# A change to a kernel

A Trainium2 kernel in Tile for eight cores. Each change is traced through the code before it is run; then its result is given, and at the end why.

## The inputs

From the reference program:

~~~python
kernel_name = 'mk_adaln_d1_jaxref_r4_60af2d'
~~~

The reference program's inputs, by name, type and shape, before any split over the cores:

~~~text
L0_attn_x: bfloat16 [4, 2048, 256]
L0_attn_Wq: bfloat16 [256, 256]
L0_attn_Wk: bfloat16 [256, 256]
L0_attn_Wv: bfloat16 [256, 256]
L0_attn_Wo: bfloat16 [256, 256]
L0_attn_bo: bfloat16 [256]
L0_attn_proj: bfloat16 [16, 64, 16]
L0_ffn_router_prob: bfloat16 [4, 512, 4]
L0_ffn_norm_w: bfloat16 [256]
L0_ffn_norm_b: bfloat16 [256]
L0_ffn_q_w: bfloat16 [256, 256]
L0_ffn_q_b: bfloat16 [256]
L0_ffn_k_w: bfloat16 [256, 256]
L0_ffn_k_b: bfloat16 [256]
L0_ffn_v_w: bfloat16 [256, 256]
L0_ffn_v_b: bfloat16 [256]
L0_ffn_o_w: bfloat16 [256, 256]
L0_ffn_o_b: bfloat16 [256]
L0_c: bfloat16 [4, 256]
L0_wmod: bfloat16 [256, 1536]
~~~

## The kernel

This version passes the check below.

~~~python
import numpy as np
import ml_dtypes
import concourse.bass as bass
from concourse import mybir
from concourse.libnrt import (
    TRN2_NUM_CORES_PER_NODE,
    PhysicalAddress,
    get_dma_mask_from_physical,
    logical_to_physical_core_id,
)
BF = mybir.dt.bfloat16
F32 = mybir.dt.float32
ALU = mybir.AluOpType
ACTF = mybir.ActivationFunctionType
AX = mybir.AxisListType
ET = mybir.EngineType
GAMMA = 0.7
EPS_F = 1e-6
EPS_LN = 1e-5
QBLOCKS = [(0, 512), (512, 256), (768, 256)]
def input_shard_spec():
    return {
        "L0_attn_x": (("core_a", "core_b"), "hbm", None),
        "L0_c": (("core_a", "core_b"), None),
    }
def _const_bf16():
    ident = np.eye(128, dtype=np.float32)
    ind = np.zeros((128, 1024), np.float32)
    for h in range(16):
        ind[h, h * 64:(h + 1) * 64] = -1.0
        ind[16 + h, h * 64:(h + 1) * 64] = -1.0
    ind8 = np.zeros((128, 8), np.float32)
    for h in range(8):
        ind8[h * 16:(h + 1) * 16, h] = 0.5
    m2 = np.zeros((128, 34), np.float32)
    m2[0:64, 0:16] = 1.0
    m2[64:128, 16:32] = 1.0
    m2[0:64, 32] = 1.0
    m2[64:128, 33] = 1.0
    return np.concatenate([ident, ind, ind8, m2], axis=1).astype(ml_dtypes.bfloat16)
def _const_f32():
    p = np.arange(128)
    out = np.zeros((8, 128, 15 + 512), np.float32)
    within = np.where(p < 32, p, np.where((p >= 64) & (p < 96), p - 32, 10000))
    main = (within < 64)
    for r in range(8):
        for seg in range(2):
            m = 256 >> (2 * (r % 2) + seg)
            for c in range(2):
                out[r, :, seg * 2 + c] = (c * 128 + p) < m
            for pair in range(4):
                out[r, :, 4 + seg * 4 + pair] = (pair * 64 + within) < m
            out[r, :, 15 + seg * 256:15 + (seg + 1) * 256] = (np.arange(256) < m)[None, :]
        out[r, :, 12] = main
        out[r, :, 13] = np.where(main, -3.0e38, 0.0)
        out[r, :, 14] = np.where(main, GAMMA, -2.0 * GAMMA)
    return out
def _phys(rank_logical, node_id_4):
    return logical_to_physical_core_id(rank_logical, node_id_4, trn_type="TRN2")
def _engines(src, dst, count):
    free = get_dma_mask_from_physical(src, dst)
    mine = [e for e in range(16) if free >> e & 1][:count]
    return sum(1 << e for e in mine), len(mine)
def kernel(tc, ins, outs):
    nc = tc.nc
    out = outs[0]
    node = TRN2_NUM_CORES_PER_NODE
    cb_t = nc.inline_tensor(_const_bf16(), name="cst_b")
    cf_t = nc.inline_tensor(_const_f32(), name="cst_f")
    IN = {k.replace("L0_", ""): v for k, v in ins.items()}
    NB = len(QBLOCKS)
    with (
        tc.sbuf_pool(name="sb", bufs=1) as sb,
        tc.sbuf_pool(name="wk", bufs=2) as wk,
        tc.psum_pool(name="ps", bufs=2) as ps,
    ):
        KVloc = sb.tile([128, 8, 33], F32, name="KVloc")
        KVrem = sb.tile([128, 8, 33], F32, name="KVrem")
        KL = [sb.tile([128, 4, 512], BF, name=f"KL{g}") for g in range(2)]
        KR = [sb.tile([128, 4, 512], BF, name=f"KR{g}") for g in range(2)]
        VL = [sb.tile([128, 4, 8, 64], BF, name=f"VL{g}") for g in range(2)]
        VR = [sb.tile([128, 4, 8, 64], BF, name=f"VR{g}") for g in range(2)]
        OUTS = [sb.tile([128, n // 128, 256], BF, name=f"OUT{j}") for j, (_, n) in enumerate(QBLOCKS)]
        OREC = [nc.dram_tensor(f"orec{j}", [8, n // 128, 128, 256], BF) for j, (_, n) in enumerate(QBLOCKS)]
        coll = tc.collective(
            replica_groups=[list(range(8))],
            shared_outs=[KVrem[:]] + [t[:] for t in KR + VR + OREC],
            sems=3 + NB,
        )
        with coll as cc:
            s_kv, s_g0, s_g1 = cc.sems[:3]
            s_out = cc.sems[3:]
            def big(name="big"):
                return ps.tile([128, 1024], F32, tag="big", name=name)
            def mm(name="mm"):
                return ps.tile([128, 512], F32, tag="mm", name=name)
            def mmb(name="mmb"):
                return ps.tile([128, 512], BF, tag="mm", name=name)
            def acc(name="acc"):
                return ps.tile([128, 512], F32, tag="acc", name=name)
            nc.scalar.preload_act_table_set("natural_log_exp_and_others")
            X = sb.tile([128, 8, 256], BF, name="X")
            xv = IN["attn_x"][0].rearrange("(t p) d -> p t d", p=128)
            CBI = sb.tile([128, 128], BF, name="CBI")
            CB = sb.tile([128, 1066], BF, name="CB")
            CF = sb.tile([128, 527], F32, name="CF")
            WN = {}
            def load_w(eng, key):
                t = sb.tile([128, 2, 256], BF, name="wn_" + key)
                eng.dma_start(out=t[:], in_=IN[key].rearrange("(c p) d -> p c d", p=128))
                WN[key] = t
            nc.sync.dma_start(out=X[:, 0:4, :], in_=xv[:, 0:4, :])
            cT = sb.tile([128, 2], BF, name="cT")
            nc.scalar.dma_start(out=cT[:], in_=IN["c"][0].rearrange("(k p) -> p k", p=128))
            nc.scalar.dma_start(out=X[:, 4:8, :], in_=xv[:, 4:8, :])
            nc.sync.dma_start(out=CBI[:], in_=cb_t[:, 0:128])
            load_w(nc.sync, "attn_Wk")
            WM = sb.tile([128, 2, 1536], BF, name="WM")
            wmv = IN["wmod"].rearrange("(k p) n -> p k n", p=128)
            PJ = sb.tile([128, 8, 16], BF, name="PJ")
            nc.scalar.dma_start(
                out=PJ[:],
                in_=IN["attn_proj"].rearrange("h m d -> (h m) d").rearrange("(j p) d -> p j d", p=128),
            )
            nc.sync.dma_start(out=WM[:, :, 0:512], in_=wmv[:, :, 0:512])
            nc.sync.dma_start(out=CB[:], in_=cb_t[:, 128:1194])
            load_w(nc.sync, "attn_Wv")
            load_w(nc.sync, "attn_Wq")
            nc.sync.dma_start(out=WM[:, :, 512:1536], in_=wmv[:, :, 512:1536])
            load_w(nc.sync, "attn_Wo")
            pid = nc.sync.partition_id()
            nc.sync.dma_start(out=CF[:], in_=cf_t[bass.ds(pid, 1), :, :].rearrange("o p f -> (o p) f"))
            BO = sb.tile([128, 256], BF, name="BO")
            OB = sb.tile([128, 256], BF, name="OB")
            nc.sync.dma_start(out=BO[:], in_=IN["attn_bo"][:].unsqueeze(0).to_broadcast([128, 256]))
            NWC = sb.tile([128, 2], BF, name="NWC")
            NBC = sb.tile([128, 2], BF, name="NBC")
            nc.sync.dma_start(out=NWC[:], in_=IN["ffn_norm_w"].rearrange("(k p) -> p k", p=128))
            nc.sync.dma_start(out=NBC[:], in_=IN["ffn_norm_b"].rearrange("(k p) -> p k", p=128))
            for key in ("ffn_k_w", "ffn_q_w", "ffn_v_w", "ffn_o_w"):
                load_w(nc.sync, key)
            nc.sync.dma_start(out=OB[:], in_=IN["ffn_o_b"][:].unsqueeze(0).to_broadcast([128, 256]))
            QBb = sb.tile([128, 4], BF, name="QBb")
            VBb = sb.tile([128, 4], BF, name="VBb")
            nc.gpsimd.memset(VBb[:], 0.0)
            qbv = IN["ffn_q_b"].rearrange("(r a d) -> a d r", a=2, d=32)
            vbv = IN["ffn_v_b"].rearrange("(r a d) -> a d r", a=2, d=32)
            for a in range(2):
                for du in range(2):
                    nc.sync.dma_start(out=QBb[a * 64 + du * 32:a * 64 + du * 32 + 32, :], in_=qbv[a])
                nc.sync.dma_start(out=VBb[a * 64:a * 64 + 32, :], in_=vbv[a])
            ident = CBI[:]
            IND = CB[:, 0:1024]
            IND8 = CB[:, 1024:1032]
            M2 = CB[:, 1032:1066]
            qlim = CF[:, 13:14]
            coef = CF[:, 14:15]
            PJN = sb.tile([128, 2, 4, 128], BF, name="PJN")
            nc.vector.memset(PJN[:], 0.0)
            epsT = sb.tile([128, 1], F32, name="epsT")
            nc.vector.memset(epsT[:], EPS_LN)
            ones_b = sb.tile([128, 128], BF, name="ones_b")
            nc.gpsimd.memset(ones_b[:], 1.0)
            ST = {}
            for nm in ("K", "Q"):
                ST[nm] = sb.tile([128, 1024], BF, name="ST" + nm)
                nc.vector.memset(ST[nm][:], 0.0)
            V1 = sb.tile([128, 8, 8, 33], BF, name="V1")
            nc.gpsimd.memset(V1[:, :, :, 32:33], 1.0)
            PJv = PJ[:].rearrange("p (c j) d -> p c j d", c=2)
            for j in range(4):
                for a in range(2):
                    nc.gpsimd.tensor_copy(
                        out=PJN[a * 64:a * 64 + 64, :, j, (2 * j + a) * 16:(2 * j + a) * 16 + 16],
                        in_=PJv[a * 64:a * 64 + 64, :, j, :],
                    )
            e0 = sb.tile([128, 2], F32, name="e0")
            sil = sb.tile([128, 2], BF, name="sil")
            nc.scalar.activation(e0[:], cT[:], ACTF.Exp, scale=-1.0)
            nc.vector.tensor_scalar(e0[:], e0[:], 1.0, None, ALU.add)
            nc.vector.reciprocal(e0[:], e0[:])
            nc.vector.tensor_tensor(sil[:], cT[:], e0[:], ALU.mult)
            WT = {}
            def wtrans(key):
                tp = mmb("tr_w")
                for ic in range(2):
                    for oc in range(2):
                        nc.tensor.transpose(
                            tp[:, ic * 256 + oc * 128:ic * 256 + (oc + 1) * 128],
                            WN[key][:, oc, ic * 128:(ic + 1) * 128], ident,
                        )
                return tp
            def wplain(key):
                tp = wtrans(key)
                t = sb.tile([128, 2, 256], BF, name="wt_" + key)
                nc.scalar.copy(t[:].rearrange("p a b -> p (a b)"), tp[:])
                WT[key] = t
            st6 = sb.tile([128, 8, 6], F32, name="st6")
            mv = sb.tile([128, 8, 2], F32, name="mv")
            rs = sb.tile([128, 8], F32, name="rs")
            xh = sb.tile([128, 8, 256], BF, name="xh", tag="xh")
            hT = [sb.tile([128, 1024], BF, name=f"hT{c}") for c in range(2)]
            def rstd(dst, var):
                nc.scalar.activation(dst, var, ACTF.Ln, bias=epsT[:])
                nc.scalar.activation(dst, dst, ACTF.Exp, scale=-0.5)
            MC = sb.tile([128, 4], F32, name="MC")
            def mod_cols():
                mc = mm("modc")
                for i in range(4):
                    for k in range(2):
                        nc.tensor.matmul(
                            mc[:, i:i + 1], WM[:, k, i * 128:(i + 1) * 128], sil[:, k:k + 1],
                            start=(k == 0), stop=(k == 1),
                        )
                nc.vector.tensor_copy(out=MC[:, 0:2], in_=mc[:, 0:2])
                nc.vector.tensor_scalar(MC[:, 2:4], mc[:, 2:4], 1.0, None, ALU.add)
            def ln1(g):
                for t in range(4 * g, 4 * g + 4):
                    nc.vector.bn_stats(st6[:, t, :], X[:, t, :])
                    nc.vector.bn_aggr(mv[:, t, :], st6[:, t, :])
                rstd(rs[:, 4 * g:4 * g + 4], mv[:, 4 * g:4 * g + 4, 1])
                for t in range(4 * g, 4 * g + 4):
                    nc.vector.tensor_scalar(
                        xh[:, t, :], X[:, t, :], mv[:, t, 0:1], rs[:, t:t + 1], ALU.subtract, ALU.mult
                    )
                if g == 0:
                    mod_cols()
                for c in range(2):
                    tp = mmb("tr_h")
                    for i in range(4):
                        nc.tensor.transpose(
                            tp[:, i * 128:(i + 1) * 128], xh[:, 4 * g + i, c * 128:(c + 1) * 128], ident
                        )
                    nc.scalar.activation(
                        hT[c][:, g * 512:(g + 1) * 512], tp[:], ACTF.Identity,
                        bias=MC[:, c:c + 1], scale=MC[:, 2 + c:3 + c],
                    )
            wplain("attn_Wk")
            ln1(0)
            ln1(1)
            PD = [sb.tile([128, 512], BF, name=f"PD{c}") for c in range(2)]
            for c in range(2):
                tp = mmb("tr_p")
                for j in range(4):
                    nc.tensor.transpose(tp[:, j * 128:(j + 1) * 128], PJN[:, c, j, :], ident)
                nc.scalar.copy(PD[c][:], tp[:])
            MX = {n: sb.tile([128, 8, 16], F32, name="MX" + n) for n in "KQ"}
            FT = {n: [sb.tile([128, 1024], BF, name=f"FT{n}{c}") for c in range(2)] for n in "KQ"}
            SQ = {n: [sb.tile([128, 1024], BF, name=f"SQ{n}{c}", tag=f"SQ{c}") for c in range(2)] for n in "KQ"}
            NN = {n: sb.tile([128, 8, 16], F32, name="NN" + n) for n in "KQ"}
            def proj_T(n, g):
                w = WT["attn_W" + n.lower()]
                sl = slice(g * 512, (g + 1) * 512)
                for c in range(2):
                    p = acc("pT") if n == "K" else mm("pT")
                    for ic in range(2):
                        nc.tensor.matmul(
                            p[:], w[:, ic, c * 128:(c + 1) * 128], hT[ic][:, sl],
                            start=(ic == 0), stop=(ic == 1),
                        )
                    nc.scalar.activation(FT[n][c][:, sl], p[:], ACTF.Copy, scale=0.25)
                    if n == "K":
                        nc.gpsimd.tensor_tensor(SQ[n][c][:, sl], FT[n][c][:, sl], FT[n][c][:, sl], ALU.mult)
                    else:
                        nc.scalar.activation(SQ[n][c][:, sl], p[:], ACTF.Square, scale=0.25)
                nn = mm("nn")
                for i in range(4):
                    t = 4 * g + i
                    for c in range(2):
                        nc.tensor.matmul(
                            nn[:, i * 16 + c * 8:i * 16 + c * 8 + 8],
                            SQ[n][c][:, t * 128:(t + 1) * 128], IND8, start=True, stop=True,
                        )
                nc.scalar.copy(NN[n][:, 4 * g:4 * g + 4, :], nn[:, 0:64].rearrange("p (t h) -> p t h", h=16))
            def pass1(n, t):
                b = big("xw1")
                for c in range(2):
                    nc.tensor.matmul(
                        b[:, c * 512:(c + 1) * 512], FT[n][c][:, t * 128:(t + 1) * 128], PD[c][:],
                        start=True, stop=True,
                    )
                nc.vector.tensor_reduce(
                    MX[n][:, t, :], b[:].rearrange("p (h m) -> p h m", m=64), AX.X, ALU.max
                )
            def shift(n, g):
                sh = wk.tile([128, 4, 16], F32, name="sh")
                shb = wk.tile([128, 4, 32], BF, name="shb")
                nc.gpsimd.tensor_tensor(
                    sh[:], MX[n][:, 4 * g:4 * g + 4, :], NN[n][:, 4 * g:4 * g + 4, :], ALU.add
                )
                nc.gpsimd.tensor_copy(out=shb[:, :, 0:16], in_=sh[:])
                nc.gpsimd.tensor_tensor(shb[:, :, 16:32], sh[:], shb[:, :, 0:16], ALU.subtract)
                tp = mmb("tr_s")
                for i in range(4):
                    nc.tensor.transpose(tp[0:32, i * 128:(i + 1) * 128], shb[:, i, :], ident)
                nc.scalar.copy(ST[n][0:32, g * 512:(g + 1) * 512], tp[0:32, :])
            def vproj(t2):
                p = mm("vp")
                for u in range(2):
                    t = 2 * t2 + u
                    for ic in range(2):
                        nc.tensor.matmul(
                            p[:, u * 256:(u + 1) * 256], hT[ic][:, t * 128:(t + 1) * 128], WT["attn_Wv"][:, ic, :],
                            start=(ic == 0), stop=(ic == 1),
                        )
                nc.scalar.copy(
                    V1[:, 2 * t2:2 * t2 + 2, :, 0:32], p[:].rearrange("p (t r d) -> p t r d", t=2, d=32)
                )
            def pass2K(t):
                b = big("xw2")
                for c in range(2):
                    nc.tensor.matmul(
                        b[:, c * 512:(c + 1) * 512], FT["K"][c][:, t * 128:(t + 1) * 128], PD[c][:],
                        start=True, stop=False,
                    )
                    nc.tensor.matmul(
                        b[:, c * 512:(c + 1) * 512], ST["K"][:, t * 128:(t + 1) * 128],
                        IND[:, c * 512:(c + 1) * 512], start=False, stop=True,
                    )
                ek = wk.tile([128, 1024], BF, name="ek")
                nc.scalar.activation(ek[:], b[:], ACTF.Exp)
                for p in range(8):
                    nc.tensor.matmul(
                        kvacc[:, p * 33:p * 33 + 33], ek[:, p * 128:(p + 1) * 128], V1[:, t, p, :],
                        start=(t == 0 and p == 0), stop=(t == 7 and p == 7), skip_group_check=True,
                    )
            silb = sb.tile([128, 2, 128], BF, name="silb")
            for k in range(2):
                nc.vector.tensor_copy(out=silb[:, k, :], in_=sil[:, k:k + 1].to_broadcast([128, 128]))
            MR = sb.tile([128, 4, 256], F32, name="MR")
            for s in range(2):
                mr = mm("modr")
                for k in range(2):
                    nc.tensor.matmul(
                        mr[:], silb[:, k, :], WM[:, k, 512 + s * 512:1024 + s * 512],
                        start=(k == 0), stop=(k == 1),
                    )
                nc.scalar.copy(MR[:, 2 * s:2 * s + 2, :].rearrange("p a b -> p (a b)"), mr[:])
            SBr = MR[:, 1, :]
            CB1 = sb.tile([128, 256], F32, name="CB1")
            nc.vector.tensor_scalar(CB1[:], MR[:, 2, :], 1.0, None, ALU.add)
            def clamp(i, name, eng):
                dst = sb.tile([128, 256], F32, name=name)
                sg = wk.tile([128, 256], F32, name="sg", bufs=1)
                ab = wk.tile([128, 256], F32, name="ab", bufs=1)
                eng.tensor_scalar(sg[:], MR[:, i, :], 0.0, 2.0, ALU.is_ge, ALU.mult)
                eng.tensor_scalar(sg[:], sg[:], -1.0, None, ALU.add)
                eng.tensor_tensor(ab[:], sg[:], MR[:, i, :], ALU.mult)
                eng.tensor_scalar(ab[:], ab[:], 0.25, None, ALU.max)
                eng.tensor_tensor(dst[:], sg[:], ab[:], ALU.mult)
                return dst
            GA = clamp(0, "GA", nc.vector)
            BOG = sb.tile([128, 256], F32, name="BOG")
            nc.gpsimd.tensor_tensor(BOG[:], BO[:], GA[:], ALU.mult)
            X1 = sb.tile([128, 8, 256], F32, name="X1")
            for t in range(8):
                nc.gpsimd.tensor_tensor(X1[:, t, :], X[:, t, :], BOG[:], ALU.add)
            proj_T("K", 0)
            for t in range(4):
                pass1("K", t)
            shift("K", 0)
            proj_T("K", 1)
            for t in range(4, 8):
                pass1("K", t)
            shift("K", 1)
            wplain("attn_Wv")
            wplain("attn_Wq")
            vproj(0)
            vproj(1)
            WOG = sb.tile([128, 2, 256], BF, name="WOG")
            tp = wtrans("attn_Wo")
            for ic in range(2):
                nc.vector.tensor_tensor(WOG[:, ic, :], tp[:, ic * 256:(ic + 1) * 256], GA[:], ALU.mult)
            NWM = sb.tile([128, 4], F32, name="NWM")
            NBM = sb.tile([128, 4], F32, name="NBM")
            nwf = sb.tile([128, 2], F32, name="nwf")
            nc.vector.tensor_copy(out=nwf[:], in_=NWC[:])
            for s in range(2):
                nc.vector.tensor_tensor(NWM[:, 2 * s:2 * s + 2], NWC[:], CF[:, 2 * s:2 * s + 2], ALU.mult)
                nc.vector.tensor_tensor(NBM[:, 2 * s:2 * s + 2], NBC[:], CF[:, 2 * s:2 * s + 2], ALU.mult)
            QB = sb.tile([128, 4], F32, name="QB")
            nc.vector.tensor_copy(out=QB[:], in_=QBb[:])
            WD = {}
            for key in ("ffn_k_w", "ffn_q_w"):
                tp = wtrans(key)
                t = sb.tile([128, 2, 512], BF, name="wd_" + key)
                tv = t[:].rearrange("p c (a u d) -> p (c a) u d", u=2, d=32)
                src = tp[:].rearrange("p (a d) -> p a d", d=32)
                nc.scalar.copy(tv[:, :, 0, :], src)
                nc.vector.tensor_copy(out=tv[:, :, 1, :], in_=src)
                WD[key] = t
            wplain("ffn_v_w")
            KW2 = sb.tile([128, 2, 512], BF, name="KW2", tag="kw2")
            for ic in range(2):
                nc.scalar.activation(
                    KW2[:, ic, :], WD["ffn_k_w"][:, ic, :], ACTF.Square, scale=nwf[:, ic:ic + 1]
                )
            sgp = mm("sig")
            for p in range(4):
                for ic in range(2):
                    nc.tensor.matmul(
                        sgp[:, p:p + 1], KW2[:, ic, p * 128:(p + 1) * 128], ones_b[:, 0:1],
                        start=(ic == 0), stop=(ic == 1),
                    )
            KBI = sb.tile([128, 4], F32, name="KBI")
            nc.vector.tensor_scalar(KBI[:], sgp[:, 0:4], 1e-30, None, ALU.add)
            nc.scalar.activation(KBI[:], KBI[:], ACTF.Ln)
            nc.scalar.activation(KBI[:], KBI[:], ACTF.Exp, scale=0.5)
            nc.vector.tensor_scalar(KBI[:], KBI[:], coef, None, ALU.mult)
            nc.vector.memset(WD["ffn_k_w"][:].rearrange("p c (a u d) -> p (c a) u d", u=2, d=32)[:, :, 1, :], 0.0)
            proj_T("Q", 0)
            kvacc = acc("kvacc")
            for t in range(4):
                pass2K(t)
                pass1("Q", t)
            shift("Q", 0)
            vproj(2)
            vproj(3)
            proj_T("Q", 1)
            for t in range(4, 8):
                pass2K(t)
                pass1("Q", t)
            shift("Q", 1)
            vs = acc("vs")
            for t in range(8):
                nc.tensor.matmul(
                    vs[:, 0:264], ones_b[:], V1[:, t, :, :].rearrange("p a b -> p (a b)"),
                    start=(t == 0), stop=(t == 7),
                )
            kvf = KVloc[:].rearrange("p a b -> p (a b)")
            nc.vector.tensor_scalar(kvf, vs[:, 0:264], EPS_F, None, ALU.mult)
            nc.vector.tensor_tensor(kvf, kvf, kvacc[:, 0:264], ALU.add)
            NE = 16
            def pair_send(transfers, sem):
                for arm in tc.SwitchCoreId([ET.Pool], n=4 * node):
                    lg = arm.logical
                    base = lg - lg % 8
                    me = arm.pa.phys
                    dst = _phys(base + ((lg % 8) ^ 1), arm.node_id_4)
                    mask, cnt = _engines(me, dst, NE)
                    assert cnt == NE, cnt
                    pa = PhysicalAddress.from_phys(dst)
                    for o, i in transfers:
                        cc.remote_dma(o, i, remote_sem=sem, pid=pa.pnc, routing_id=pa.rid, dma_engine_mask=mask)
            pair_send([(KVrem[:], KVloc[:])], s_kv)
            cc.wait_inc(s_kv, NE, acquire=[KVrem[:]])
            EQ = sb.tile([128, 8, 1024], BF, name="EQ")
            def pass2Q(g):
                sl = slice(g * 512, (g + 1) * 512)
                for p2 in range(4):
                    b = big("xwq")
                    for i in range(2):
                        p = 2 * p2 + i
                        c = p // 4
                        nc.tensor.matmul(
                            b[:, i * 512:(i + 1) * 512], PD[c][:, (p % 4) * 128:(p % 4 + 1) * 128],
                            FT["Q"][c][:, sl], start=True, stop=False,
                        )
                        nc.tensor.matmul(
                            b[:, i * 512:(i + 1) * 512], IND[:, p * 128:(p + 1) * 128],
                            ST["Q"][:, sl], start=False, stop=True,
                        )
                    nc.scalar.activation(
                        EQ[:, 2 * p2:2 * p2 + 2, sl], b[:].rearrange("p (a b) -> p a b", a=2), ACTF.Exp
                    )
            for g in range(2):
                nc.gpsimd.memset(VL[g][:, :, :, 32:64], 1.0)
            pass2Q(0)
            pass2Q(1)
            KVB = sb.tile([128, 8, 34], BF, name="KVB")
            KVE = sb.tile([128, 8, 34], BF, name="KVE")
            nc.vector.tensor_tensor(KVloc[:], KVloc[:], KVrem[:], ALU.add)
            nc.vector.tensor_tensor(
                KVB[:, :, 0:32], KVloc[:, :, 0:32], M2[:, 0:32].unsqueeze(1).to_broadcast([128, 8, 32]), ALU.mult
            )
            nc.vector.tensor_tensor(
                KVB[:, :, 32:34], KVloc[:, :, 32:33].to_broadcast([128, 8, 2]),
                M2[:, 32:34].unsqueeze(1).to_broadcast([128, 8, 2]), ALU.mult,
            )
            nc.vector.tensor_scalar(
                KVE[:].rearrange("p a b -> p (a b)"), KVB[:].rearrange("p a b -> p (a b)"), EPS_F, None, ALU.mult
            )
            H2 = sb.tile([128, 8, 256], F32, name="H2")
            Y2 = sb.tile([128, 8, 256], BF, name="Y2", tag="xh")
            sa1 = sb.tile([128, 8, 6], F32, name="sa1")
            ma1 = sb.tile([128, 8, 2], F32, name="ma1")
            ra1 = sb.tile([128, 8], F32, name="ra1")
            sa2 = sb.tile([128, 8, 6], F32, name="sa2")
            ma2 = sb.tile([128, 8, 2], F32, name="ma2")
            ra2 = sb.tile([128, 8], F32, name="ra2")
            XN = [[sb.tile([128, 512], BF, name=f"XN{g}{c}") for c in range(2)] for g in range(2)]
            QA = [sb.tile([128, 4, 512], BF, name=f"QA{g}") for g in range(2)]
            def attn1(t):
                a = acc("nd") if t < 4 else mm("nd")
                for p in range(8):
                    nc.tensor.matmul(
                        a[:, p * 34:(p + 1) * 34], EQ[:, p, t * 128:(t + 1) * 128], KVB[:, p, :],
                        start=(p == 0), stop=False, skip_group_check=True,
                    )
                nc.tensor.matmul(
                    a[:, 0:272], ones_b[:], KVE[:].rearrange("p a b -> p (a b)"),
                    start=False, stop=True, skip_group_check=True,
                )
                av = a[:, 0:272].rearrange("p (r f) -> p r f", f=34)
                dn = wk.tile([128, 8, 2], F32, name="dn")
                nc.vector.tensor_scalar(dn[:], av[:, :, 32:34], 64.0 * EPS_F, None, ALU.add)
                nc.vector.reciprocal(dn[:], dn[:])
                at = wk.tile([128, 256], BF, name="at")
                nc.vector.tensor_tensor(
                    at[:].rearrange("p (r a d) -> p r a d", a=2, d=16),
                    av[:, :, 0:32].rearrange("p r (a d) -> p r a d", a=2),
                    dn[:].unsqueeze(3).to_broadcast([128, 8, 2, 16]), ALU.mult,
                )
                tp = mmb("tr_a")
                for c in range(2):
                    nc.tensor.transpose(tp[:, c * 128:(c + 1) * 128], at[:, c * 128:(c + 1) * 128], ident)
                aT = wk.tile([128, 256], BF, name="aT")
                nc.scalar.copy(aT[:], tp[:, 0:256])
                wo = mm("wo")
                for c in range(2):
                    nc.tensor.matmul(
                        wo[:, 0:256], aT[:, c * 128:(c + 1) * 128], WOG[:, c, :], start=(c == 0), stop=(c == 1)
                    )
                nc.vector.tensor_tensor(X1[:, t, :], wo[:, 0:256], X1[:, t, :], ALU.add)
                nc.vector.bn_stats(sa1[:, t, :], X1[:, t, :])
                nc.vector.bn_aggr(ma1[:, t, :], sa1[:, t, :])
                rstd(ra1[:, t:t + 1], ma1[:, t, 1:2])
                nc.vector.scalar_tensor_tensor(
                    H2[:, t, :], X1[:, t, :], ma1[:, t, 0:1], CB1[:], ALU.subtract, ALU.mult
                )
                nc.vector.scalar_tensor_tensor(
                    H2[:, t, :], H2[:, t, :], ra1[:, t:t + 1], SBr, ALU.mult, ALU.add
                )
                nc.vector.bn_stats(sa2[:, t, :], H2[:, t, :])
                nc.vector.bn_aggr(ma2[:, t, :], sa2[:, t, :])
                rstd(ra2[:, t:t + 1], ma2[:, t, 1:2])
                nc.vector.tensor_scalar(
                    Y2[:, t, :], H2[:, t, :], ma2[:, t, 0:1], ra2[:, t:t + 1], ALU.subtract, ALU.mult
                )
            def qkv(g):
                for c in range(2):
                    tp = mmb("tr_y")
                    for i in range(4):
                        nc.tensor.transpose(
                            tp[:, i * 128:(i + 1) * 128], Y2[:, 4 * g + i, c * 128:(c + 1) * 128], ident
                        )
                    if g == 0 and c == 0:
                        nc.scalar.activation(
                            XN[g][c][:], tp[:], ACTF.Identity,
                            bias=NBM[:, 2 * g + c:2 * g + c + 1], scale=NWM[:, 2 * g + c:2 * g + c + 1],
                        )
                    else:
                        nc.vector.tensor_scalar(
                            XN[g][c][:], tp[:], NWM[:, 2 * g + c:2 * g + c + 1],
                            NBM[:, 2 * g + c:2 * g + c + 1], ALU.mult, ALU.add,
                        )
                def kq(p):
                    if g == 0:
                        b = big("qk")
                        m = [b[:, 0:512], b[:, 512:1024]]
                    else:
                        m = [mm("qk1")[:], mm("qk2")[:]]
                    for i, key in enumerate(("ffn_k_w", "ffn_q_w")):
                        for ic in range(2):
                            nc.tensor.matmul(
                                m[i], WD[key][:, ic, p * 128:(p + 1) * 128], XN[g][ic][:],
                                start=(ic == 0), stop=(ic == 1),
                            )
                    if g == 0:
                        nc.scalar.activation(KL[g][:, p, :], m[0], ACTF.Identity, bias=KBI[:, p:p + 1])
                    else:
                        nc.vector.tensor_scalar(KL[g][:, p, :], m[0], KBI[:, p:p + 1], None, ALU.add)
                    nc.vector.tensor_scalar(QA[g][:, p, :], m[1], QB[:, p:p + 1], qlim, ALU.add, ALU.max)
                def vv(i):
                    m = mm("v2")
                    for ic in range(2):
                        nc.tensor.matmul(
                            m[:, 0:256], XN[g][ic][:, i * 128:(i + 1) * 128], WT["ffn_v_w"][:, ic, :],
                            start=(ic == 0), stop=(ic == 1),
                        )
                    src = m[:, 0:256].rearrange("p (h d) -> p h d", d=32)
                    if g == 0:
                        nc.scalar.copy(VL[g][:, i, :, 0:32], src)
                    else:
                        nc.vector.tensor_copy(out=VL[g][:, i, :, 0:32], in_=src)
                for p in range(4):
                    kq(p)
                    vv(p)
                pair_send([(KR[g][:], KL[g][:]), (VR[g][:], VL[g][:])], (s_g0, s_g1)[g])
                cc.wait_inc((s_g0, s_g1)[g], 2 * NE, acquire=[KR[g][:], VR[g][:]])
            for t in range(4):
                attn1(t)
            qkv(0)
            for t in range(4, 8):
                attn1(t)
            qkv(1)
            OT = [sb.tile([128, 4, n], BF, name=f"OT{j}") for j, (_, n) in enumerate(QBLOCKS)]
            PART = [sb.tile([128, 512], F32, name=f"PART{p}") for p in range(4)]
            OWS = []
            RC = []
            def out_weights():
                late = sb.tile([128, 1], BF, name="late")
                gate = nc.gpsimd.tensor_copy(out=late[:], in_=QA[1][:, 3, 0:1])
                with tc.issue_after(gate.ins):
                    for j in range(NB):
                        nc.gpsimd.memset(OT[j][:], 0.0)
                    out_weights_body()
            def out_weights_body():
                GB = clamp(3, "GB", nc.gpsimd)
                GBM = [sb.tile([128, 256], F32, name=f"GBM{s}") for s in range(2)]
                for s in range(2):
                    nc.gpsimd.tensor_tensor(GBM[s][:], GB[:], CF[:, 15 + s * 256:15 + (s + 1) * 256], ALU.mult)
                    OWS.append(sb.tile([128, 4, 256], BF, name=f"OWS{s}"))
                    RC.append(sb.tile([128, 256], F32, name=f"RC{s}"))
                OWN = sb.tile([128, 2, 512], BF, name="OWN", tag="kw2")
                nc.gpsimd.memset(OWN[:], 0.0)
                nc.gpsimd.tensor_copy(
                    out=OWN[:].rearrange("p c (a u d) -> p (c a) u d", u=2, d=32)[:, :, 0, :],
                    in_=WN["ffn_o_w"][:].rearrange("p c (a d) -> p (c a) d", d=32),
                )
                for p2 in range(2):
                    tp = mmb("tr_o")
                    for i in range(2):
                        for oc in range(2):
                            nc.tensor.transpose(
                                tp[:, i * 256 + oc * 128:i * 256 + (oc + 1) * 128],
                                OWN[:, oc, (2 * p2 + i) * 128:(2 * p2 + i + 1) * 128], ident,
                            )
                    for i in range(2):
                        for s in range(2):
                            p = 2 * p2 + i
                            nc.vector.scalar_tensor_tensor(
                                OWS[s][:, p, :], tp[:, i * 256:(i + 1) * 256],
                                CF[:, 4 + s * 4 + p:5 + s * 4 + p], GBM[s][:], ALU.mult, ALU.mult,
                            )
                VBB = sb.tile([128, 4, 128], BF, name="VBB")
                for p in range(4):
                    nc.gpsimd.tensor_copy(out=VBB[:, p, :], in_=VBb[:, p:p + 1].to_broadcast([128, 128]))
                for s in range(2):
                    rp = mm("rc")
                    for p in range(4):
                        nc.tensor.matmul(
                            rp[:, 0:256], VBB[:, p, :], OWS[s][:, p, :], start=(p == 0), stop=(p == 3)
                        )
                    nc.gpsimd.tensor_tensor(RC[s][:], OB[:], GBM[s][:], ALU.mult)
                    nc.vector.tensor_tensor(RC[s][:], RC[s][:], rp[:, 0:256], ALU.add)
                for t in range(8):
                    nc.gpsimd.tensor_tensor(H2[:, t, :], H2[:, t, :], GB[:], ALU.mult)
                    nc.gpsimd.tensor_tensor(X1[:, t, :], X1[:, t, :], H2[:, t, :], ALU.add)
                    nc.gpsimd.tensor_tensor(X1[:, t, :], X1[:, t, :], RC[t // 4][:], ALU.add)
            LOC0 = [(0, 0, i) for i in range(4)]
            REM0 = [(1, 0, i) for i in range(4)]
            LATE = [(0, 1, i) for i in range(4)] + [(1, 1, i) for i in range(4)]
            steps = []
            def add_steps(j, p, kbs, first, last, kind):
                n = QBLOCKS[j][1]
                m = 512 // n
                for i in range(0, len(kbs), m):
                    steps.append(
                        dict(j=j, p=p, kbs=kbs[i:i + m], start=first and i == 0,
                             stop=last and i + m >= len(kbs), kind=kind)
                    )
            for p in (0, 2):
                add_steps(0, p, LOC0, True, False, 0)
                add_steps(0, p + 1, LOC0, True, False, 0)
                add_steps(0, p, REM0, False, True, 0)
                add_steps(0, p + 1, REM0, False, True, 0)
            for p in range(4):
                add_steps(0, p, LATE, True, True, 1)
            for j in range(1, NB):
                for p in range(4):
                    add_steps(j, p, LOC0 + REM0 + LATE, True, True, 2)
            accs = {}
            def emit_qk(st):
                j, p, n = st["j"], st["p"], QBLOCKS[st["j"]][1]
                q0 = QBLOCKS[j][0]
                g, qs = q0 // 512, slice(q0 % 512, q0 % 512 + n)
                b = big("sc")
                for i, (rem, kg, kk) in enumerate(st["kbs"]):
                    Ks = (KL, KR)[rem][kg]
                    for ab in range(2):
                        rows = slice(ab * 64, ab * 64 + 64)
                        nc.tensor.matmul(
                            b[:, ab * 512 + i * n:ab * 512 + (i + 1) * n], Ks[rows, p, kk * 128:(kk + 1) * 128],
                            QA[g][rows, p, qs], start=True, stop=True, skip_group_check=True,
                        )
                st["b"] = b
            def emit_exp(st):
                P = wk.tile([128, 1024], BF, name="P", bufs=3)
                nc.scalar.activation(P[:], st["b"][:], ACTF.Exp, scale=0.0625)
                st["P"] = P
            def emit_pv(st):
                j, p, n = st["j"], st["p"], QBLOCKS[st["j"]][1]
                if st["start"]:
                    accs[p] = acc("pv")
                a = accs[p]
                for i, (rem, kg, kk) in enumerate(st["kbs"]):
                    Vs = (VL, VR)[rem][kg]
                    for ab in range(2):
                        nc.tensor.matmul(
                            a[ab * 64:ab * 64 + 64, 0:n], Vs[:, kk, 2 * p + ab, :],
                            st["P"][:, ab * 512 + i * n:ab * 512 + (i + 1) * n],
                            start=st["start"] and i == 0, stop=st["stop"] and i == len(st["kbs"]) - 1,
                            skip_group_check=True,
                        )
                if not st["stop"]:
                    return
                if st["kind"] == 0:
                    nc.vector.tensor_copy(out=PART[p][:], in_=a[:])
                    return
                if st["kind"] == 1:
                    nc.vector.tensor_tensor(PART[p][:], PART[p][:], a[:], ALU.add)
                    a = PART[p]
                R = wk.tile([128, 512], F32, name="R")
                nc.vector.reciprocal(R[:, 0:n], a[:, 0:n])
                for ab in range(2):
                    o = ab * 64
                    nc.vector.tensor_tensor(
                        OT[j][o:o + 32, p, :], a[o:o + 32, 0:n], R[o + 32:o + 64, 0:n], ALU.mult
                    )
                if p == 3:
                    finish_block(j)
            def finish_block(j):
                q0, n = QBLOCKS[j]
                g = q0 // 512
                for i in range(n // 128):
                    m = mm("op")
                    for p in range(4):
                        nc.tensor.matmul(
                            m[:, 0:256], OT[j][:, p, i * 128:(i + 1) * 128], OWS[g][:, p, :],
                            start=(p == 0), stop=(p == 3),
                        )
                    nc.vector.tensor_tensor(OUTS[j][:, i, :], m[:, 0:256], X1[:, q0 // 128 + i, :], ALU.add)
                NEO = 16
                for arm in tc.SwitchCoreId([ET.Pool], n=4 * node):
                    lg = arm.logical
                    r = lg % 8
                    dst = _phys(lg - r, arm.node_id_4)
                    if r == 0:
                        total = sum(
                            _engines(_phys(lg + s, arm.node_id_4), dst, NEO)[1] for s in range(1, 8)
                        )
                        cc.wait_inc(s_out[j], total, acquire=[OREC[j][:]])
                        continue
                    mask, cnt = _engines(arm.pa.phys, dst, NEO)
                    pa = PhysicalAddress.from_phys(dst)
                    cc.remote_dma(
                        OREC[j][r].rearrange("t p d -> p t d"), OUTS[j][:], remote_sem=s_out[j],
                        pid=pa.pnc, routing_id=pa.rid, dma_engine_mask=mask,
                    )
                ov = out.rearrange("b (u s) d -> (b u) s d", u=2)[:, q0:q0 + n, :]
                for arm in tc.SwitchCoreId([ET.SP], n=4 * node):
                    if arm.logical % 8 != 0:
                        continue
                    nc.sync.dma_start(out=ov[0].rearrange("(t p) d -> p t d", p=128), in_=OUTS[j][:])
                    nc.sync.dma_start(
                        out=ov[1:8], in_=OREC[j][1:8].rearrange("r t p d -> r (t p) d")
                    )
            emit_qk(steps[0])
            emit_qk(steps[1])
            for i, st in enumerate(steps):
                emit_exp(st)
                if i + 2 < len(steps):
                    emit_qk(steps[i + 2])
                emit_pv(st)
                if i == 16:
                    out_weights()
~~~

## The check

Each version is built for the chip and then run in the instruction-level simulator with its race detector on. The run must end, and the outputs must be finite and agree with the reference within bounds. A version can fail by a data race, a semaphore race, a deadlock, NaN or inf, wrong values, a read of memory that it has not written, or a refusal by the build. The simulator fills memory that was never written with NaN and refuses most reads of bytes that still belong to an earlier tile. Tile gives a tile its slot at its first write; tiles of one tag take their slots in the order in which the code first writes them, while other ready work may be reordered; a deadlock over slots is found when the kernel is built.

## Change 1, to the kernel above

~~~diff
--- before.py
+++ after.py
@@ -93,11 +93,11 @@
             def big(name="big"):
                 return ps.tile([128, 1024], F32, tag="big", name=name)
             def mm(name="mm"):
-                return ps.tile([128, 512], F32, tag="mm", name=name)
+                return ps.tile([128, 512], F32, tag="s", name=name, bufs=4)
             def mmb(name="mmb"):
-                return ps.tile([128, 512], BF, tag="mm", name=name)
+                return ps.tile([128, 512], BF, tag="s", name=name, bufs=4)
             def acc(name="acc"):
-                return ps.tile([128, 512], F32, tag="acc", name=name)
+                return ps.tile([128, 512], F32, tag="s", name=name, bufs=4)
             nc.scalar.preload_act_table_set("natural_log_exp_and_others")
             X = sb.tile([128, 8, 256], BF, name="X")
             xv = IN["attn_x"][0].rearrange("(t p) d -> p t d", p=128)
@@ -273,15 +273,23 @@
                         )
                 nc.scalar.copy(NN[n][:, 4 * g:4 * g + 4, :], nn[:, 0:64].rearrange("p (t h) -> p t h", h=16))
             def pass1(n, t):
-                b = big("xw1")
+                if n == "K":
+                    b = big("xw1")
+                    hs = [b[:, 0:512], b[:, 512:1024]]
+                else:
+                    hs = [mm("xw1a")[:], mm("xw1b")[:]]
                 for c in range(2):
                     nc.tensor.matmul(
-                        b[:, c * 512:(c + 1) * 512], FT[n][c][:, t * 128:(t + 1) * 128], PD[c][:],
-                        start=True, stop=True,
-                    )
-                nc.vector.tensor_reduce(
-                    MX[n][:, t, :], b[:].rearrange("p (h m) -> p h m", m=64), AX.X, ALU.max
-                )
+                        hs[c], FT[n][c][:, t * 128:(t + 1) * 128], PD[c][:], start=True, stop=True,
+                    )
+                    if n == "Q":
+                        nc.vector.tensor_reduce(
+                            MX[n][:, t, c * 8:c * 8 + 8], hs[c].rearrange("p (h m) -> p h m", m=64), AX.X, ALU.max
+                        )
+                if n == "K":
+                    nc.vector.tensor_reduce(
+                        MX[n][:, t, :], b[:].rearrange("p (h m) -> p h m", m=64), AX.X, ALU.max
+                    )
             def shift(n, g):
                 sh = wk.tile([128, 4, 16], F32, name="sh")
                 shb = wk.tile([128, 4, 32], BF, name="shb")
@@ -365,8 +373,66 @@
             shift("K", 1)
             wplain("attn_Wv")
             wplain("attn_Wq")
-            vproj(0)
-            vproj(1)
+            kvacc = acc("kvacc")
+            for t in range(8):
+                if t % 2 == 0:
+                    vproj(t // 2)
+                pass2K(t)
+                if t == 0:
+                    proj_T("Q", 0)
+                elif t == 4:
+                    proj_T("Q", 1)
+                if t > 0:
+                    pass1("Q", t - 1)
+                if t == 4:
+                    shift("Q", 0)
+            pass1("Q", 7)
+            shift("Q", 1)
+            vs = acc("vs")
+            for t in range(8):
+                nc.tensor.matmul(
+                    vs[:, 0:264], ones_b[:], V1[:, t, :, :].rearrange("p a b -> p (a b)"),
+                    start=(t == 0), stop=(t == 7),
+                )
+            kvf = KVloc[:].rearrange("p a b -> p (a b)")
+            nc.vector.tensor_scalar(kvf, vs[:, 0:264], EPS_F, None, ALU.mult)
+            nc.vector.tensor_tensor(kvf, kvf, kvacc[:, 0:264], ALU.add)
+            NE = 16
+            def pair_send(transfers, sem):
+                for arm in tc.SwitchCoreId([ET.Pool], n=4 * node):
+                    lg = arm.logical
+                    base = lg - lg % 8
+                    me = arm.pa.phys
+                    dst = _phys(base + ((lg % 8) ^ 1), arm.node_id_4)
+                    mask, cnt = _engines(me, dst, NE)
+                    assert cnt == NE, cnt
+                    pa = PhysicalAddress.from_phys(dst)
+                    for o, i in transfers:
+                        cc.remote_dma(o, i, remote_sem=sem, pid=pa.pnc, routing_id=pa.rid, dma_engine_mask=mask)
+            pair_send([(KVrem[:], KVloc[:])], s_kv)
+            cc.wait_inc(s_kv, NE, acquire=[KVrem[:]])
+            EQ = sb.tile([128, 8, 1024], BF, name="EQ")
+            def pass2Q(g):
+                sl = slice(g * 512, (g + 1) * 512)
+                for p2 in range(4):
+                    b = big("xwq")
+                    for i in range(2):
+                        p = 2 * p2 + i
+                        c = p // 4
+                        nc.tensor.matmul(
+                            b[:, i * 512:(i + 1) * 512], PD[c][:, (p % 4) * 128:(p % 4 + 1) * 128],
+                            FT["Q"][c][:, sl], start=True, stop=False,
+                        )
+                        nc.tensor.matmul(
+                            b[:, i * 512:(i + 1) * 512], IND[:, p * 128:(p + 1) * 128],
+                            ST["Q"][:, sl], start=False, stop=True,
+                        )
+                    nc.scalar.activation(
+                        EQ[:, 2 * p2:2 * p2 + 2, sl], b[:].rearrange("p (a b) -> p a b", a=2), ACTF.Exp
+                    )
+            for g in range(2):
+                nc.gpsimd.memset(VL[g][:, :, :, 32:64], 1.0)
+            pass2Q(0)
             WOG = sb.tile([128, 2, 256], BF, name="WOG")
             tp = wtrans("attn_Wo")
             for ic in range(2):
@@ -408,65 +474,6 @@
             nc.scalar.activation(KBI[:], KBI[:], ACTF.Exp, scale=0.5)
             nc.vector.tensor_scalar(KBI[:], KBI[:], coef, None, ALU.mult)
             nc.vector.memset(WD["ffn_k_w"][:].rearrange("p c (a u d) -> p (c a) u d", u=2, d=32)[:, :, 1, :], 0.0)
-            proj_T("Q", 0)
-            kvacc = acc("kvacc")
-            for t in range(4):
-                pass2K(t)
-                pass1("Q", t)
-            shift("Q", 0)
-            vproj(2)
-            vproj(3)
-            proj_T("Q", 1)
-            for t in range(4, 8):
-                pass2K(t)
-                pass1("Q", t)
-            shift("Q", 1)
-            vs = acc("vs")
-            for t in range(8):
-                nc.tensor.matmul(
-                    vs[:, 0:264], ones_b[:], V1[:, t, :, :].rearrange("p a b -> p (a b)"),
-                    start=(t == 0), stop=(t == 7),
-                )
-            kvf = KVloc[:].rearrange("p a b -> p (a b)")
-            nc.vector.tensor_scalar(kvf, vs[:, 0:264], EPS_F, None, ALU.mult)
-            nc.vector.tensor_tensor(kvf, kvf, kvacc[:, 0:264], ALU.add)
-            NE = 16
-            def pair_send(transfers, sem):
-                for arm in tc.SwitchCoreId([ET.Pool], n=4 * node):
-                    lg = arm.logical
-                    base = lg - lg % 8
-                    me = arm.pa.phys
-                    dst = _phys(base + ((lg % 8) ^ 1), arm.node_id_4)
-                    mask, cnt = _engines(me, dst, NE)
-                    assert cnt == NE, cnt
-                    pa = PhysicalAddress.from_phys(dst)
-                    for o, i in transfers:
-                        cc.remote_dma(o, i, remote_sem=sem, pid=pa.pnc, routing_id=pa.rid, dma_engine_mask=mask)
-            pair_send([(KVrem[:], KVloc[:])], s_kv)
-            cc.wait_inc(s_kv, NE, acquire=[KVrem[:]])
-            EQ = sb.tile([128, 8, 1024], BF, name="EQ")
-            def pass2Q(g):
-                sl = slice(g * 512, (g + 1) * 512)
-                for p2 in range(4):
-                    b = big("xwq")
-                    for i in range(2):
-                        p = 2 * p2 + i
-                        c = p // 4
-                        nc.tensor.matmul(
-                            b[:, i * 512:(i + 1) * 512], PD[c][:, (p % 4) * 128:(p % 4 + 1) * 128],
-                            FT["Q"][c][:, sl], start=True, stop=False,
-                        )
-                        nc.tensor.matmul(
-                            b[:, i * 512:(i + 1) * 512], IND[:, p * 128:(p + 1) * 128],
-                            ST["Q"][:, sl], start=False, stop=True,
-                        )
-                    nc.scalar.activation(
-                        EQ[:, 2 * p2:2 * p2 + 2, sl], b[:].rearrange("p (a b) -> p a b", a=2), ACTF.Exp
-                    )
-            for g in range(2):
-                nc.gpsimd.memset(VL[g][:, :, :, 32:64], 1.0)
-            pass2Q(0)
-            pass2Q(1)
             KVB = sb.tile([128, 8, 34], BF, name="KVB")
             KVE = sb.tile([128, 8, 34], BF, name="KVE")
             nc.vector.tensor_tensor(KVloc[:], KVloc[:], KVrem[:], ALU.add)
@@ -590,6 +597,7 @@
                 cc.wait_inc((s_g0, s_g1)[g], 2 * NE, acquire=[KR[g][:], VR[g][:]])
             for t in range(4):
                 attn1(t)
+            pass2Q(1)
             qkv(0)
             for t in range(4, 8):
                 attn1(t)
~~~

### Trace

1. Hunks, in the diff's order.
 - `mm`, `mmb` and `acc` move from tags "mm" and "acc" (2 slots each) to one tag "s" with `bufs=4`.
 - `pass1`: "K" keeps a two-bank `big`; "Q" takes two "s" tiles and reduces each half into `MX[n][:, t, c * 8:c * 8 + 8]`.
 - The loop of `vproj`, `pass2K`, `proj_T("Q")`, `pass1("Q")` and `shift("Q")` is interleaved anew and moves ahead of the `WOG`/`WD`/`KBI` block. `vs`, `kvf`, the first `pair_send`, `s_kv` and `pass2Q(0)` move with it.
 - The old copies are removed.
 - `pass2Q(1)` goes between `attn1(3)` and `qkv(0)`.

2. PSUM space. "big" is [128, 1024] F32, 4 KiB, 2 slots: 4 banks. "s" is at most 2 KiB, 4 slots: 4 banks. Total 8, which is the whole PSUM and the same as the former 4+2+2. A BF tile of 1 KiB is padded to a bank. The `bufs=` argument on a tile already appears in `wk.tile(..., name="P", bufs=3)`.

3. Names. `pass2K` reads `kvacc` as a closure variable, and `kvacc = acc("kvacc")` stands before the new loop. `pair_send`, `NE`, `EQ` and `pass2Q` are each defined once, before first use; `qkv` calls `pair_send` later. In `pass1`, `b` exists only for "K", and both its later uses are under `if n == "K"`.

4. `pass1("Q")` shapes. `PD[c]` has 512 columns, 8 heads of 64. `hs[c].rearrange("p (h m) -> p h m", m=64)` is [128, 8, 64], reduced to [128, 8]. With c=0 and c=1 it fills columns 0:8 and 8:16, all 16 that `shift` reads. Each matmul writes one whole bank with `start=True`; the reduce has one PSUM input and an F32 SBUF output.

5. Loop by hand. t=0: `vproj(0)` writes V1 tiles 0,1; `pass2K(0)` reads V1 tile 0; `proj_T("Q", 0)` follows. t=1: `pass2K(1)`, `pass1("Q", 0)`. t=4: `vproj(2)` writes 4,5; `pass2K(4)`; `proj_T("Q", 1)`; `pass1("Q", 3)`; `shift("Q", 0)`, by when MX rows 0..3 and NN group 0 are written. t=5: `pass1("Q", 4)` reads FT columns from 512, written at t=4. t=7: `pass2K(7)`, `pass1("Q", 6)`; afterwards `pass1("Q", 7)` and `shift("Q", 1)`. V1 tile 7 comes from `vproj(3)` at t=6. Every read has its writer earlier in the code.

6. Can `kvacc` starve tag "s"? It is first written in `pass2K(0)` and read last by `kvf, kvf, kvacc[:, 0:264]`. Between them come pT, pT, nn, vp, xw1a, xw1b, tr_s and vs, using the three other slots. Slots come from a pool of free ones, so a held slot need not be reused in rotation. pT is released by two ScalarE readers, nn and vp by a ScalarE copy, xw1a/xw1b by one VectorE reduce each, tr_s by a copy. None of those readers needs an "s" tile first written later. `vs` takes one slot beside `kvacc`, and both are freed by the `kvf` lines. No cycle is found.

7. Does the order of first writes itself cycle? `kvacc` must precede pT of "Q". Its first matmul needs `ek`, which needs a "big" slot, ST["K"] and FT["K"]. Those come from `shift("K", ·)` and `proj_T("K", ·)`, whose "s" tiles are earlier. The `modr` tiles, waiting on the `WM` DMA, now hold back pT of "K"; that costs time, while the DMA depends on nothing in this tag.

8. Accumulation bits. `kvacc` uses `start=(t == 0 and p == 0)` only, then overwrites clear columns and adds on later t. The Trainium skill's PSUM page says `first_mm` clears the whole bank on the quadrants written, so another tile sharing that bank would be fatal. The slot is one bank held to the end, so `vs`, transposes and pT, which do clear bits, land in other banks. `nd` similarly starts at p == 0 in a bank of its own.

9. `pass2Q` placement. `pass2Q(0)` follows both shifts and writes EQ columns 0:512; `attn1(0..3)` reads `EQ[:, p, t * 128:(t + 1) * 128]`, at most column 511. `pass2Q(1)` writes 512:1024 before `attn1(4)`. Its "big" tiles precede the `qk` tiles of `qkv(0)` in the code and are freed by their Exp alone.

10. The KV exchange. KVloc is finished by `kvf`, then `pair_send`, then `cc.wait_inc(s_kv, NE, acquire=[KVrem[:]])`. The in-place `KVloc + KVrem` stays after both, so the add still carries the wait for KVrem and the write-after-read on KVloc's send. Sixteen engines make NE = 16; `assert cnt == NE` guards it. No removed line took a wait with it. The lowering of `remote_dma` and `wait_inc` is not printed.

11. Does Pool block something needed for the peer's send? Before the wait Pool has the X1 adds, SQ for "K" and the shift casts. The block moved behind the exchange (WOG, NWM, WD, KW2, KBI) runs on PE, ACT and DVE, and none of it feeds KVloc. All cores run the same order.

12. Moved setup. WOG is still before `attn1`; NWM, NBM, WD, WT["ffn_v_w"], KBI and QB before `qkv(0)`. GA and CF are written earlier. KW2 keeps its tag "kw2" ahead of OWN. The `VL` memset of columns 32:64 precedes `qkv`, whose copies fill 0:32.

13. Later use of "s". `qkv(1)` needs at most qk1, qk2 and v2 for one step, with VectorE readers. In the steps, pv(p) and pv(p+1) are both held. At i == 16 pv(2) is held while two tr_o and two rc are first written before pv(3). rc waits for Pool work behind the gate and hence possibly behind the `s_g1` wait. That wait needs the peer's `qkv(1)`, whose tiles precede all steps. pv(0) and pv(1) are freed by PART copies that wait on no rc. `op` tiles come one by one after OT; at most one pv remains unreleased then. This closes.

14. Weighing. No unordered access, unwritten read or space excess was found. The riskiest new arrangement is `kvacc` held through the Q passes in a four-slot tag; the free-pool allocation and the independent readers of step 6 close it. The remaining doubt is a slot deadlock at build, should allocation act differently from that. The forecast is that the version passes.

Verdict before the run: it passes the check (chance of passing: 84 in 100).

### Result

The version passed the check.

## Why change 1 passed

A near version read memory that it had not written, or went out of bounds:

~~~text
concourse.bass_interp.WorkerFailure: Worker process crashed during simulation: 1 (exit code 1), 2 (exit code 1), 3 (exit code 1), 4 (exit code 1), 5 (exit code 1), 6 (exit code 1), 7 (exit code 1), 8 (exit code 1)
Worker 1 raised RuntimeError: Attempt to read data for sbuf tensor MXQ_289 (id: 59) accessed memory that's partially uninitialized
(The other workers' errors are in this exception's `raised`, and on stderr.)
~~~

From that version to this one:

~~~diff
--- before.py
+++ after.py
@@ -383,7 +383,8 @@
                 elif t == 4:
                     proj_T("Q", 1)
-                    shift("Q", 0)
                 if t > 0:
                     pass1("Q", t - 1)
+                if t == 4:
+                    shift("Q", 0)
             pass1("Q", 7)
             shift("Q", 1)
~~~

The place that could most easily break is the delayed `pass1("Q", t - 1)`. `shift("Q", 0)` adds `MX[n][:, 4 * g:4 * g + 4, :]`, so for g=0 it needs rows 0 to 3. Row 3 is written only by `pass1("Q", 3)`, which the loop issues at t=4 under `if t > 0:`. Here `if t == 4:` with `shift("Q", 0)` stands after that call, so all four rows are written. `shift("Q", 1)` likewise follows `pass1("Q", 7)`.

The near version had `shift("Q", 0)` inside `elif t == 4:`, before `pass1("Q", 3)`. Only rows 0 to 2 had a writer then. A dependency on a writer that comes later in the code is not a read-after-write, so nothing holds the Pool add back. The message agrees: tensor `MXQ_289` was read while "partially uninitialized". The message names no instruction, but the add in `shift` is the only reader of MX in the code. The deciding rule comes from the code's order together with the simulator's refusal of unwritten bytes.

The other risk is tag "s". `kvacc` keeps one of four slots until `kvf`, and the build accepted that.

On a chip. No chip run of this version is shown, and a pass in the simulator leaves that open.

The trace in hindsight. The forecast was right. Step 5 decided it: at t=4 it put `pass1("Q", 3)` before `shift("Q", 0)` "by when MX rows 0..3 and NN group 0 are written", exactly the order the near version lacked. Step 7 is right that the `modr` tiles now hold back pT of "K": before the change the two had separate tags, "mm" and "acc". Step 13 has a false reason: it puts the Pool work that rc waits for "possibly behind the `s_g1` wait". By default `cc.wait_inc` executes nothing and holds no engine; this core's later reads and writes of `KR[1]` and `VR[1]` wait for that count, and rc depends on neither. The question in step 11 rests on the same idea of a wait that blocks Pool. The conclusions of both steps stand. The pass settles the doubt in steps 6 and 14 over a slot deadlock at build. Step 6 leaned on a free-pool allocation, and step 10 left the lowering of `remote_dma` and `wait_inc` unread.

To carry over. When a loop is software-pipelined so that a producer runs one trip late, as `pass1("Q", t - 1)` does, check that each consumer of a whole group of its rows stands in the code after the call that writes the group's last row.
